# A change to a kernel

A Trainium2 kernel in Tile for eight cores. Each change is traced through the code before it is run; then its result is given, and at the end why.

## The inputs

From the reference program:

~~~python
kernel_name = 'mk_audio_tower_d1_tok_audfeat2048_r4_898000'
~~~

The reference program's inputs, by name, type and shape, before any split over the cores:

~~~text
x: bfloat16 [64, 750, 1]
L0_tok_W: bfloat16 [512, 128]
L0_tok_b: bfloat16 [512]
L0_attn_Wq: bfloat16 [512, 2048]
L0_attn_bq: bfloat16 [2048]
L0_attn_Wk: bfloat16 [512, 2048]
L0_attn_bk: bfloat16 [2048]
L0_attn_Wv: bfloat16 [512, 2048]
L0_attn_bv: bfloat16 [2048]
L0_attn_Wo: bfloat16 [2048, 512]
L0_attn_bo: bfloat16 [512]
L0_ffn_gate_w: bfloat16 [2816, 512]
L0_ffn_down_w: bfloat16 [512, 1408]
L0_ffn_gate_norm_w: bfloat16 [512]
L0_ffn_down_norm_w: bfloat16 [1408]
~~~

## The kernel

This version passes the check below.

~~~python
import concourse.bass as bass
from concourse import mybir
from concourse.libnrt import CoreAddress
from concourse.replica_groups import get_dma_mask_from_physical, logical_to_physical_core_id
BF = mybir.dt.bfloat16
F16 = mybir.dt.float16
F32 = mybir.dt.float32
ALU = mybir.AluOpType
ACT = mybir.ActivationFunctionType
AX = mybir.AxisListType
AXES = ("core_a", "core_b", "hbm")
NB = 8
T = 10
D = 512
H = 16
INTER = 1408
GC = 352
DC = 64
NEG = -1.0e30
SCALE = 1.0 / (128.0 ** 0.5)
M16 = 1536.0
M32 = 12582912.0
EPS = 1e-5
def input_shard_spec():
    return {
        "x": (AXES, None, None),
        "L0_attn_Wq": (None, AXES),
        "L0_attn_Wk": (None, AXES),
        "L0_attn_Wv": (None, AXES),
        "L0_attn_bv": (AXES,),
        "L0_attn_Wo": (AXES, None),
        "L0_ffn_gate_w": (AXES, None),
        "L0_ffn_down_w": (AXES, None),
    }
def kernel(tc, ins, outs):
    nc = tc.nc
    ET = mybir.EngineType
    with (
        tc.sbuf_pool(name="sb", bufs=1) as sb,
        tc.psum_pool(name="pf", bufs=1) as pf,
        tc.psum_pool(name="ps", bufs=4) as ps,
        tc.manual_schedule(engines={ET.PE, ET.Activation, ET.DVE, ET.Pool, ET.SP}),
    ):
        body(tc, nc, ins, outs, sb, pf, ps)
def body(tc, nc, ins, outs, sb, pf, ps):
    vec, act, pe, pool = nc.vector, nc.scalar, nc.tensor, nc.gpsimd
    out = outs[0].rearrange("b t d -> (b t) d")
    def bank(shape, dt=F32):
        return ps.tile(shape, dt, name="bank", tag="bank")
    def tile(shape, dt, name):
        return sb.tile(shape, dt, name=name)
    def row(name):
        return ins[name].rearrange("(o n) -> o n", o=1)
    def mm(o, lhsT, rhs, start, stop=True):
        pe.matmul(o, lhsT, rhs, start=start, stop=stop, skip_group_check=True)
    x8 = tile([NB, 750], BF, "x8")
    W = tile([128, 4, 128], BF, "W")
    bcol = tile([128, 4], BF, "bcol")
    bb = tile([1, 512], BF, "bb")
    Eb = tile([34, 514], BF, "Eb")
    Eall = Eb[0:32, :]
    wq = tile([128, 4, 256], BF, "wq")
    wk = tile([128, 4, 256], BF, "wk")
    gw = tile([128, 3, 512], BF, "gw")
    dwa = tile([64, 4, 256], BF, "dwa")
    dwb = tile([64, 4, 96], BF, "dwb")
    wv = tile([128, 4, 256], BF, "wv")
    wo = tile([128, 2, 512], BF, "wo")
    cbq = tile([128, 8, 256], BF, "cbq")
    cbk = tile([128, 8, 256], BF, "cbk")
    cv4 = tile([128, 2, 4], BF, "cv4")
    nc.vector.memset(cv4[:], 0.0)
    g1 = tile([96, 512], BF, "g1")
    g2a = tile([4, 256], BF, "g2a")
    g2m = tile([1, 4, 96], BF, "g2m")
    ld = nc.sync.dma_start
    act.dma_start(out=wq[:], in_=ins["L0_attn_Wq"].rearrange("(c d) n -> d c n", d=128))
    ld(out=W[:], in_=ins["L0_tok_W"].rearrange("(c d) p -> d c p", d=128))
    act.dma_start(out=bb[0:1, :], in_=row("L0_tok_b"))
    ld(out=x8[:], in_=ins["x"].rearrange("b s o -> b (s o)"))
    ld(out=bcol[:], in_=ins["L0_tok_b"].rearrange("(c d) -> d c", d=128))
    ld(out=gw[:, 0:2, :], in_=ins["L0_ffn_gate_w"][0:256, :].rearrange("(c d) n -> d c n", c=2))
    ld(out=gw[0:96, 2, :], in_=ins["L0_ffn_gate_w"][256:352, :])
    for t, n in ((wk, "L0_attn_Wk"), (wv, "L0_attn_Wv")):
        for c in range(2):
            sel = slice(2 * c, 2 * c + 2)
            ld(out=t[:, sel, :], in_=ins[n].rearrange("(c d) n -> d c n", c=4)[:, sel, :])
    ld(out=cv4[:].rearrange("p h j -> p (h j)")[:, 1:8:6], in_=ins["L0_attn_bv"].rearrange("(h d) -> d h", d=128))
    ld(out=Eb[33:34, 2:514], in_=row("L0_attn_bo"))
    act.preload_act_table(ACT.Exp)
    fillsrc = tile([128, 512], BF, "fillsrc")
    vec.memset(fillsrc[:], 0.0)
    mean_w = tile([128, 128], BF, "mean_w")
    vec.memset(mean_w[:], 1.0 / 512.0)
    ones = tile([2, 128], BF, "ones")
    vec.memset(ones[:], 1.0)
    ones32 = tile([128, 128], F32, "ones32")
    vec.memset(ones32[:], 1.0)
    wsum = tile([128, 4], F32, "wsum")
    vec.memset(wsum[:], 0.0)
    PT96 = tile([128, 3, 32], BF, "PT96")
    vec.memset(PT96[:], 0.0)
    PT80 = tile([128, 96], BF, "PT80")
    vec.memset(PT80[:], 0.0)
    st2 = tile([96, 2], F32, "st2")
    vec.memset(st2[:], 1.0)
    m16 = tile([128, 1], F32, "m16")
    vec.memset(m16[:], M16)
    nm16 = tile([128, 1], F32, "nm16")
    vec.memset(nm16[:], -M16)
    UT = [tile([128, 4, 96], BF, "UT%d" % i) for i in range(4)]
    for u in UT:
        vec.memset(u[:, :, 90:96], 0.0)
    wT = tile([34, 96], BF, "wT")
    vec.memset(wT[:], 1.0)
    R2 = tile([128, 90], BF, "R2")
    st2b = tile([96, 4, 32], BF, "st2b")
    vec.memset(st2b[:], 0.0)
    irep = tile([96, 32], F32, "irep")
    Pblk = tile([96, 3, 128], BF, "Pblk")
    vec.memset(Pblk[:], 0.0)
    onesb = tile([128, 1], BF, "onesb")
    vec.memset(onesb[:], 1.0)
    ident = tile([128, 128], BF, "ident")
    pool.memset(ident[:], 1.0)
    pool.affine_select(out=ident[:], in_=ident[:], pattern=[[-1, 128]], compare_op=ALU.is_equal,
                       fill=0.0, base=0, channel_multiplier=1)
    dTb = pf.tile([128, 12, DC], BF, name="dTp")
    dTp = dTb[:, 0:11, :]
    LB = [pf.tile([128, 512], F32, name="LB%d" % i) for i in range(2)]
    L = [b[0:96, 0:256].rearrange("p (h t) -> p h t", h=8) for b in LB]
    h2f = pf.tile([128, 512], F32, name="h2")
    h2 = h2f[0:96, :]
    H = [h2f[0:96, 2:258], LB[0][0:96, 256:384], LB[1][0:96, 256:384]]
    HA = [h2f[0:96, 0:258], H[1], H[2]]
    HS = [slice(0, 258), slice(258, 386), slice(386, 514)]
    HC = [slice(0, 256), slice(256, 384), slice(384, 512)]
    def warm(b, n):
        for _ in range(n):
            mm(b[0:96, 0:256], mean_w[:, 0:96], fillsrc[:, 0:256], True)
    Mq = tile([128, 256], BF, "Mq")
    Mk = tile([128, 256], BF, "Mk")
    cqrow = tile([128, 256], BF, "cqrow")
    ckrow = tile([128, 256], BF, "ckrow")
    Mqall = tile([128, 8, 256], BF, "Mqall")
    Mkall = tile([128, 8, 256], BF, "Mkall")
    wsgall = tile([128, 8, 3], F32, "wsgall")
    wsdall = tile([128, 8, 1], F32, "wsdall")
    Mvo = [tile([128, 514], BF, "Mvo%d" % i) for i in range(2)]
    for t in Mvo:
        nc.gpsimd.memset(t[:, 1:2], 0.0)
    Mvoall = [tile([128, 8, n], BF, "Mvoall%d" % i) for i, n in enumerate((514, 258, 256))]
    E4 = tile([4, 514], BF, "E4")
    nc.gpsimd.memset(E4[:, 1:2], 0.0)
    gT = [tile([128, 4, n], BF, "gT%d" % i) for i, n in enumerate((256, 96))]
    gall = [tile([128, 8, 4, 256], BF, "gall0"), tile([128, 4, 8, 96], BF, "gall1")]
    dT = tile([128, 11, DC], BF, "dT")
    dall = tile([128, 8, 11, DC], BF, "dall")
    finall = [tile([80, 8, n], BF, "finall%d" % i) for i, n in enumerate((256, 256))]
    shared = [Mqall[:], Mkall[:], cbq[0:97:32], cbk[0:97:32], wsgall[:], wsdall[:], Mvoall[0][:], Mvoall[1][:], Mvoall[2][:], Eall[:],
              gall[0][:], gall[1][:], dall[:], finall[0][:], finall[1][:]]
    with tc.collective(replica_groups=[list(range(8))], shared_outs=shared, sems=len(shared)) as cc:
        used = []
        def gather(dst, src, pat="R p f -> S p R f"):
            i = len(used)
            used.append(i)
            inc = cc.remote_dma_broadcast_einops(dst, src, remote_sem=cc.sems[i], repeat=pat)
            return lambda: cc.wait_inc(cc.sems[i], inc, acquire=[dst])
        ld(out=cbq[1:98:32], in_=ins["L0_attn_bq"].rearrange("(o r n) -> o r n", o=1, r=8).to_broadcast([4, 8, 256]))
        ld(out=cbk[1:98:32], in_=ins["L0_attn_bk"].rearrange("(o r n) -> o r n", o=1, r=8).to_broadcast([4, 8, 256]))
        kb2 = tile([80, 1], F32, "kb2")
        pool.memset(kb2[:], EPS * (EPS / 127.0) ** 2)
        mhalf = tile([128, 1], F32, "mhalf")
        pool.memset(mhalf[:], -0.5)
        mone = tile([128, 1], F32, "mone")
        pool.memset(mone[:], -1.0)
        w32 = tile([96, 8, 2, 2], BF, "w32")
        pool.memset(w32[:], 1.0)
        ident16 = tile([128, 128], F16, "ident16")
        pool.tensor_copy(ident16[:], ident[:])
        identf = tile([96, 96], F32, "identf")
        pool.tensor_copy(identf[:], ident[0:96, 0:96])
        repl = tile([32, 3, 32], BF, "repl")
        pool.tensor_copy(repl[:], ident[0:32, 0:32].unsqueeze(1).to_broadcast([32, 3, 32]))
        mask0 = tile([32, 32], BF, "mask0")
        pool.memset(mask0[:], NEG)
        for k in range(T):
            pool.affine_select(out=mask0[:], in_=mask0[:], pattern=[[-1, 32]], compare_op=ALU.not_equal,
                               fill=0.0, base=-3 * k, channel_multiplier=1)
        maskh = tile([32, 8, 32], BF, "maskh")
        pool.tensor_copy(maskh[:], mask0[:].unsqueeze(1).to_broadcast([32, 8, 32]))
        warm(h2, 8)
        mps = bank([128, 128])
        for c in range(4):
            mm(mps[:], mean_w[:], W[:, c, :], c == 0, c == 3)
        Wc = tile([128, 4, 129], BF, "Wc")
        for c in range(2):
            sel = slice(2 * c, 2 * c + 2)
            vec.tensor_tensor(out=Wc[:, sel, 0:128], in0=W[:, sel, :], in1=mps[:].unsqueeze(1).to_broadcast([128, 2, 128]),
                              op=ALU.subtract)
        wtp = bank([128, 4, 128], BF)
        for c in range(4):
            pe.transpose(wtp[:, c, :], W[:, c, :], ident[:])
        WT = tile([128, 514], BF, "WT")
        wts = tile([128, 1], F32, "wts")
        act.activation(out=WT[:, 2:514], in_=wtp[:].rearrange("p c d -> p (c d)"), func=ACT.Copy, accum_out=wts[:])
        xt = bank([128, T, NB], BF)
        for n in range(T):
            pe.transpose(xt[:, n, :], x8[:, 64 * n:64 * n + 128], ident[0:NB, 0:NB])
        vec.tensor_copy(PT96[:, 0:2, 0:30].rearrange("p g (n b) -> p g n b", b=3),
                        xt[:, :, 0:6].rearrange("p n (g b) -> p g n b", g=2))
        vec.tensor_copy(PT96[:, 2, 0:30].rearrange("p (n b) -> p n b", b=3)[:, :, 0:2], xt[:, :, 6:8])
        act.copy(PT80[:, 0:80].rearrange("p (b n) -> p n b", b=NB), xt[:])
        mq = bank([128, 256])
        for c in range(4):
            mm(mq[:], Wc[:, c, 0:128], wq[:, c, :], c == 0, c == 3)
        mpb = LB[1][:, 0:1]
        for c in range(4):
            mm(mpb, mean_w[:], bcol[:, c:c + 1], c == 0, c == 3)
        act.copy(Mq[:], mq[:])
        wait_Mq = gather(Mqall[:], Mq[:])
        pool.tensor_copy(Eb[32:33, 2:514], bb[0:1, :])
        mm(h2, PT96[:].rearrange("p g t -> p (g t)"), WT[:, 2:514], True, False)
        mm(h2, ones[0:1, 0:96], bb[0:1, :], False)
        def w_abs(r):
            vec.tensor_reduce(out=wsum[:, r:r + 1], in_=gw[:, r, :], axis=AX.X, op=ALU.add, apply_absolute_value=True)
        w_abs(0)
        vec.tensor_tensor(out=Wc[:, :, 128], in0=bcol[:], in1=mpb.to_broadcast([128, 4]), op=ALU.subtract)
        st = tile([96, 6], F32, "st")
        vec.bn_stats(out=st[:], in_=h2)
        mv1 = tile([96, 2], F32, "mv1")
        vec.bn_aggr(out=mv1[:], in_=st[:])
        vec.tensor_scalar(out=mv1[:, 1:2], in0=mv1[:, 1:2], scalar1=EPS, scalar2=None, op0=ALU.add)
        rstd = st2[:, 0:1]
        mk = bank([128, 256])
        for c in range(4):
            mm(mk[:], Wc[:, c, 0:128], wk[:, c, :], c == 0, c == 3)
        act.copy(Mk[:], mk[:])
        wait_Mk = gather(Mkall[:], Mk[:])
        pool.tensor_tensor(out=st2[:, 0:1], in0=mv1[:, 1:2], in1=mhalf[0:96, :], op=ALU.pow)
        w_abs(1)
        cqp = bank([128, 256])
        for c in range(4):
            mm(cqp[:], Wc[:, c, 128:129].to_broadcast([128, 128]), wq[:, c, :], c == 0)
        act.copy(cqrow[:], cqp[:])
        wait_cq = gather(cbq[0:97:32], cqrow[0:97:32])
        mvT = tile([128, 2, 128], BF, "mvT")
        def mv_mm(h):
            mv = bank([128, 129])
            for c in range(4):
                mm(mv[:], wv[:, c, 128 * h:128 * h + 128], Wc[:, c, :], c == 0, c == 3)
            act.copy(mvT[:, h, :], mv[:, 0:128])
            act.copy(cv4[:, h, 2 * h:2 * h + 1], mv[:, 128:129])
        mv_mm(0)
        mv_mm(1)
        ptok = bank([96, 128], BF)
        pe.transpose(ptok[:], PT96[:].rearrange("p g t -> p (g t)"), ident[:])
        ckp = bank([128, 256])
        for c in range(4):
            mm(ckp[:], Wc[:, c, 128:129].to_broadcast([128, 128]), wk[:, c, :], c == 0)
        act.copy(ckrow[:], ckp[:])
        Pn = tile([96, 128], BF, "Pn")
        vec.tensor_scalar(out=Pn[:], in0=ptok[:], scalar1=rstd, scalar2=None, op0=ALU.mult)
        pool.tensor_copy(wo[0:96, 0, 0:1], Pn[:, 0:1])
        for h in range(2):
            ld(out=wo[:, h, :], in_=ins["L0_attn_Wo"][128 * h:128 * h + 128, :])
        wait_ck = gather(cbk[0:97:32], ckrow[0:97:32])
        gabs = tile([96, 512], BF, "gabs")
        act.activation(out=gabs[:], in_=gw[0:96, 2, :], func=ACT.Abs, accum_out=wsum[0:96, 2:3])
        wait_wsg = gather(wsgall[:], wsum[:, 0:3])
        pool.memset(dwa[:, 0, 0:1], 0.0)
        pool.memset(dwb[:, 0, 0:1], 0.0)
        dwd = ins["L0_ffn_down_w"].rearrange("p (r n) -> p r n", r=4)
        ld(out=dwa[:], in_=dwd[:, :, 0:256])
        ld(out=dwb[:], in_=dwd[:, :, 256:352])
        ld(out=g1[:], in_=row("L0_ffn_gate_norm_w").to_broadcast([96, 512]))
        g2d = ins["L0_ffn_down_norm_w"].rearrange("(r n) -> r n", r=4)
        ld(out=g2a[:], in_=g2d[:, 0:256])
        ld(out=g2m[:], in_=g2d[:, 256:352].unsqueeze(0))
        bsum = tile([34, 1], F32, "bsum")
        bjunk = tile([34, 512], BF, "bjunk")
        act.activation(out=bjunk[32:34, :], in_=Eb[32:34, 2:514], func=ACT.Copy, accum_out=bsum[32:34, :])
        pool.tensor_copy(Eb[32:34, 0:1], bsum[32:34, :])
        pool.tensor_tensor(out=Eb[32:34, 1:2], in0=bsum[32:34, :], in1=Eb[32:34, 0:1], op=ALU.subtract)
        pool.tensor_copy(WT[:, 0:1], wts[:])
        pool.tensor_tensor(out=WT[:, 1:2], in0=wts[:], in1=WT[:, 0:1], op=ALU.subtract)
        bones = tile([96, 3, 32], BF, "bones")
        pool.memset(bones[:], 1.0)
        pool.affine_select(out=bones[:], in_=bones[:], pattern=[[-32, 3], [0, 32]], compare_op=ALU.is_ge,
                           fill=0.0, base=0, channel_multiplier=1)
        pool.affine_select(out=bones[:], in_=bones[:], pattern=[[32, 3], [0, 32]], compare_op=ALU.is_ge,
                           fill=0.0, base=31, channel_multiplier=-1)
        pool.memset(finall[0][:, 1:8, :], 0.0)
        vec.tensor_copy(st2b[:, :, 0:2], st2[:].unsqueeze(1).to_broadcast([96, 4, 2]))
        pnp = bank([128, 96], BF)
        pe.transpose(pnp[:], Pn[:], ident[0:96, 0:96])
        PnT = tile([128, 90], BF, "PnT")
        vec.tensor_copy(PnT[:].rearrange("p (g t) -> p g t", g=3), pnp[:].rearrange("p (g t) -> p g t", g=3)[:, :, 0:30])
        r2p = bank([128, 96], BF)
        pe.transpose(r2p[:], st2b[:].rearrange("p q j -> p (q j)"), ident[0:96, 0:96])
        vec.tensor_copy(R2[:].rearrange("p (g t) -> p g t", g=3), r2p[:].rearrange("p (g t) -> p g t", g=3)[:, :, 0:30])
        vec.tensor_reduce(out=irep[:], in_=ident[0:96, 0:96].rearrange("p (g j) -> p j g", g=3), axis=AX.X, op=ALU.add)
        dg = tile([96, 32], BF, "dg")
        vec.tensor_scalar(out=dg[:], in0=irep[:], scalar1=rstd, scalar2=None, op0=ALU.mult)
        for g in range(3):
            vec.tensor_copy(Pblk[32 * g:32 * g + 32, g, :], Pn[32 * g:32 * g + 32, :])
        def mean_abs(wait, allt, n, name, P, sp):
            wait()
            k = allt.shape[1] * allt.shape[2]
            sp = sp[:, 0:k]
            pe.matmul(sp, ones32[:, 0:P], allt[:].rearrange("p r j -> p (r j)"), start=True, stop=True, skip_group_check=True)
            junk = tile([P, k], F32, name + "j")
            m = tile([P, 1], F32, name + "m")
            act.activation(out=junk[:], in_=sp, func=ACT.Identity, scale=1.0 / n, accum_out=m[:])
            inv = tile([P, 1], F32, name + "i")
            pool.tensor_scalar(out=m[:], in0=m[:], scalar1=EPS, scalar2=None, op0=ALU.max)
            pool.tensor_tensor(out=inv[:], in0=m[:], in1=mone[0:P, :], op=ALU.pow)
            return m, inv
        warm(LB[0], 2)
        wait_Mq()
        Q = tile([128, 3, 160, 3], BF, "Q")
        K = tile([128, 2, 8, 90], BF, "K")
        Qv = Q[:].rearrange("p g (n k) b -> p k (g n) b", k=16)
        qb = [bank([128, 4, 90]) for _ in range(4)]
        for blk in range(16):
            mm(qb[blk // 4][:, blk % 4, :], Mqall[:, blk // 2, 128 * (blk % 2):128 * (blk % 2) + 128], PnT[:], blk % 4 == 0, False)
        wait_cq()
        for k in range(4):
            for b4 in range(4):
                r, o = 2 * b4 + k // 2, 128 * (k % 2)
                mm(qb[b4][:, k, :], cbq[32 * b4:32 * b4 + 2, r, o:o + 128], R2[32 * b4:32 * b4 + 2, :], False)
        for b4 in range(4):
            src = qb[b4][:].rearrange("p k (m b) -> p k m b", b=3)
            (vec.tensor_copy, act.copy)[b4 % 2](Qv[:, 4 * b4:4 * b4 + 4], src)
        wait_Mk()
        kb = [b[:, 0:360].rearrange("p (k n) -> p k n", k=4) for b in (LB[0], LB[1], h2f)] + [bank([128, 4, 90])]
        for b4 in range(4):
            for k in range(4):
                mm(kb[b4][:, k, :], Mkall[:, 4 * (b4 % 2) + k, 128 * (b4 // 2):128 * (b4 // 2) + 128], PnT[:], k == 0, False)
        wait_ck()
        for k in range(4):
            for b4 in range(4):
                mm(kb[b4][:, k, :], cbk[32 * b4:32 * b4 + 2, 4 * (b4 % 2) + k, 128 * (b4 // 2):128 * (b4 // 2) + 128],
                   R2[32 * b4:32 * b4 + 2, :], False)
        def k_ev(b4, e):
            e(K[:, b4 // 2, 4 * (b4 % 2):4 * (b4 % 2) + 4, :], kb[b4][:])
        k_ev(0, vec.tensor_copy)
        k_ev(1, act.copy)
        wait_Mvo, mvb = [], []
        def mvo(h):
            b = bank([128, 512])
            mm(b[:], mvT[:, h, :], wo[:, h, :], True)
            mvb.append(b)
        def mvo_ev(h):
            with nc.allow_low_precision(reason="the row sum travels as a weight column"):
                act.activation(out=Mvo[h][:, 2:514], in_=mvb[h][:], func=ACT.Copy, accum_out=Mvo[h][:, 0:1])
        def mvo_ag(k):
            src = Mvo[0][:] if k == 0 else Mvo[1][:, (0, 258)[k - 1]:(258, 514)[k - 1]]
            wait_Mvo.append(gather(Mvoall[k][:], src))
        mvo(0)
        mvo_ev(0)
        mvo_ag(0)
        k_ev(2, vec.tensor_copy)
        k_ev(3, act.copy)
        wmg, wig = mean_abs(wait_wsg, wsgall, 2.0 * INTER * D, "g", 128, bank([128, 512]))
        gq = tile([128, 3, 512], F16, "gq")
        def blk(a, b, k):
            if k < 8:
                return a[:, k % 4, 128 * (k // 4):128 * (k // 4) + 128]
            return b.rearrange("p r n -> p (r n)")[:, 128 * (k - 8):128 * (k - 8) + 128]
        for i in range(2):
            if i:
                for kc in range(11):
                    pe.transpose(dTp[:, kc, :], blk(dwa[:], dwb[:], kc), ident[0:64, 0:64])
            mm(L[i], repl[:].rearrange("p g j -> p (g j)"), maskh[:], True, False)
            for r in range(8):
                h = 2 * r + i
                for g in range(3):
                    mm(L[i][32 * g:32 * g + 30, r, 0:30], Q[:, g, h * T:h * T + T, :].rearrange("p t b -> p (t b)"),
                       K[:, i, r, 30 * g:30 * g + 30], False)
        gcp = dTb[:, 11, :]
        for b in range(2):
            pe.transpose(gcp[:, 4 * b:4 * b + 4], g2a[:, 128 * b:128 * b + 128], ident[0:4, 0:4])
        for m in range(3):
            pe.transpose(gcp[:, 8 + 2 * m:9 + 2 * m], g2m[:].rearrange("o r q -> o (r q)")[:, 128 * m:128 * m + 128], ident[0:1, 0:1])
        mx = tile([96, 2, 8], F32, "mx")
        Ds = [tile([96, 4, 32], F32, "Ds%d" % i) for i in range(4)]
        Ex = [tile([96, 4, 32], BF, "Ex%d" % i) for i in range(4)]
        sm = tile([96, 2, 8], F32, "sm")
        A = [tile([96, 4, 32], BF, "A%d" % i) for i in range(4)]
        AT = [tile([96, 4, 32], BF, "AT%d" % i) for i in range(4)]
        wtmp = tile([96, 2, 8, 32], F32, "wtmp")
        wred = tile([96, 2, 8], F32, "wred")
        rbc = tile([96, 32], BF, "rbc")
        ub = [None] * 4
        wait_g = [None, None]
        vt, ac = vec.tensor_copy, act.copy
        def sl(ch):
            return ch // 2, slice(4 * (ch % 2), 4 * (ch % 2) + 4)
        def s_max(ch):
            i, s = sl(ch)
            vec.tensor_reduce(out=mx[:, i, s], in_=L[i][:, s, :], axis=AX.X, op=ALU.max)
        def s_exp(ch, m=True):
            i, s = sl(ch)
            if m:
                s_max(ch)
            vec.tensor_tensor(out=Ds[ch][:], in0=L[i][:, s, :], in1=mx[:, i, s].unsqueeze(2).to_broadcast([96, 4, 32]), op=ALU.subtract)
            act.activation(out=Ex[ch][:], in_=Ds[ch][:], func=ACT.Exp, scale=SCALE)
        def s_norm(ch):
            i, s = sl(ch)
            vec.tensor_reduce(out=sm[:, i, s], in_=Ex[ch][:], axis=AX.X, op=ALU.add)
            vec.reciprocal(out=sm[:, i, s], in_=sm[:, i, s])
            (pool if ch < 3 else vec).tensor_tensor(out=A[ch][:], in0=Ex[ch][:], op=ALU.mult,
                                                    in1=sm[:, i, s].unsqueeze(2).to_broadcast([96, 4, 32]))
        def s_t(ch):
            vec.transpose(out=AT[ch][:].rearrange("p h t -> p (h t)"), in_=A[ch][:].rearrange("p h t -> p (h t)"))
        def s_w(ch):
            i, s = sl(ch)
            pool.tensor_tensor(out=wtmp[:, i, s], in0=A[ch][:], in1=rbc[:].unsqueeze(1).to_broadcast([96, 4, 32]), op=ALU.mult)
        def u_mm(ch):
            ub[ch] = bank([128, 3, 4, 30])
            for g in range(3):
                mm(ub[ch][:, g], Pblk[:, g, :], AT[ch][:, :, 0:30].rearrange("p h (n b) -> p h b n", b=3), g == 0)
        def u_ev(ch, parts):
            lo = 0
            for e, n in parts:
                e(UT[ch][:, lo:lo + n, 0:90].rearrange("p h (g j) -> p h g j", g=3),
                  ub[ch][:, :, lo:lo + n, :].rearrange("p g h j -> p h g j"))
                lo += n
        def o_mm(ch, ks=range(4), half=None, js=range(3)):
            i, s = sl(ch)
            for k in ks:
                if half is None:
                    for j in js:
                        mm(HA[j], UT[ch][:, k, :], Mvoall[0][:, s.start + k, HS[j]], False, False)
                else:
                    o = max(half - 1, 0) * 128
                    n = (258, 128, 128)[half]
                    mm(HA[half], UT[ch][:, k, :], Mvoall[1 + (half > 0)][:, s.start + k, o:o + n], False, False)
        def w_red(i):
            vec.tensor_reduce(out=wred[:, i], in_=wtmp[:, i], axis=AX.X, op=ALU.add)
            vec.tensor_copy(w32[:, :, i, 0], wred[:, i, :])
        gtp = [None, None]
        def gate_t(j, bs=range(2)):
            if 0 in bs:
                gtp[j] = bank([128, 4, (256, 96)[j]], F16)
            for b in bs:
                for kc in range(4):
                    if j == 0:
                        pe.transpose(gtp[0][:, kc, 128 * b:128 * b + 128], gq[:, b, kc * 128:kc * 128 + 128], ident16[:])
                    elif b == 0:
                        pe.transpose(gtp[1][:, kc, :], gq[0:96, 2, kc * 128:kc * 128 + 128], ident16[0:96, 0:96])
        def gate_ev(j, kc=slice(0, 4)):
            act.activation(out=gT[j][:, kc], in_=gtp[j][:, kc], func=ACT.Sign, bias=nm16[:])
        def gate_ag(j):
            wait_g[j] = gather(gall[j][:], gT[j][:], ("R p c f -> S p R c f", "R p c f -> S p c R f")[j])
        def gate_q(lo, n, P=128, e=pool):
            e.tensor_scalar(out=gq[0:P, lo:lo + n, :], in0=gw[0:P, lo:lo + n, :], scalar1=wig[0:P, :], scalar2=M16,
                               op0=ALU.mult, op1=ALU.add)
        s_exp(0)
        mvo(1)
        e4 = bank([4, 512])
        for h in range(2):
            mm(e4[:], cv4[:, h, :], wo[:, h, :], h == 0, h == 1)
        fb = bank([128, 512])
        warm(fb, 2)
        rbp = fb[0:96, 0:32]
        mm(rbp, bones[:].rearrange("p g j -> p (g j)"), dg[:], True)
        s_exp(1)
        dabs = tile([128, 11, DC], BF, "dabs")
        act.activation(out=dabs[:], in_=dTp, func=ACT.Abs, accum_out=wsum[:, 3:4])
        mvo_ev(1)
        for j in range(2):
            mm(HA[j], PT80[:], WT[:, HS[j]], True, False)
        s_norm(0)
        gate_q(1, 1)
        wait_wsd = gather(wsdall[:], wsum[:, 3:4])
        mvo_ag(1)
        mvo_ag(2)
        s_exp(2)
        act.copy(rbc[:], rbp)
        s_norm(1)
        s_t(0)
        gate_q(0, 1, e=vec)
        s_max(3)
        u_mm(0)
        gate_t(0)
        u_ev(0, [(vt, 4)])
        with nc.allow_low_precision(reason="the row sum travels as a weight column"):
            act.activation(out=E4[:, 2:514], in_=e4[:], func=ACT.Copy, accum_out=E4[:, 0:1])
        s_exp(3, False)
        gate_ev(0, slice(0, 1))
        s_t(1)
        wait_Mvo[0]()
        o_mm(0, [0], js=range(2))
        mm(HA[2], PT80[:], WT[:, HS[2]], True, False)
        o_mm(0, [0], js=[2])
        u_mm(1)
        u_ev(1, [(ac, 4)])
        gate_ev(0, slice(1, 4))
        o_mm(0, range(1, 4))
        wait_E = gather(Eall, E4[:], "R p f -> S (R p) f")
        s_w(0)
        s_norm(2)
        s_norm(3)
        s_w(1)
        s_t(2)
        s_t(3)
        w_red(0)
        o_mm(1, range(2))
        u_mm(2)
        u_ev(2, [(vt, 4)])
        u_mm(3)
        u_ev(3, [(ac, 4)])
        o_mm(1, range(2, 4))
        s_w(2)
        s_w(3)
        gate_ag(0)
        pool.memset(finall[1][:, 1:8, :], 0.0)
        gate_q(2, 1, 96)
        act.preload_act_table(ACT.Silu)
        w_red(1)
        g2f = tile([128, 11, 80], BF, "g2f")
        vec.tensor_copy(g2f[:, 8:11, :], gcp[:, 8:14:2].unsqueeze(2).to_broadcast([128, 3, 80]))
        wait_Mvo[1]()
        o_mm(2, half=0)
        wtp2 = bank([32, 96], BF)
        pe.transpose(wtp2[:], w32[:].rearrange("p r i j -> p (r i j)"), ident[0:96, 0:96])
        vec.tensor_copy(wT[0:32, 0:90].rearrange("p (g b n) -> p g b n", g=3, b=3),
                        wtp2[:].rearrange("p (g t) -> p g t", g=3)[:, :, 0:30].rearrange("p g (n b) -> p g b n", b=3))
        vec.tensor_copy(g2f[:, 0:8, :], gcp[:, 0:8].unsqueeze(2).to_broadcast([128, 8, 80]))
        o_mm(3, half=0)
        wait_E()
        mm(HA[0], wT[:], Eb[:, HS[0]], False)
        K1 = (EPS / 127.0) ** 2
        KV = (1.0 + EPS) * K1 / D
        m2 = tile([96, 1], F32, "m2")
        vec.tensor_scalar(out=m2[:], in0=HA[0][:, 0:1], scalar1=HA[0][:, 1:2], scalar2=1.0 / D, op0=ALU.add, op1=ALU.mult)
        y1 = tile([96, 513], F32, "y1")
        YS = [slice(0, 256), slice(257, 385), slice(385, 513)]
        ss = tile([96, 3], F32, "ss")
        vj = tile([96, 512], BF, "vj")
        def y_of(j):
            vec.scalar_tensor_tensor(out=y1[:, YS[j]], in0=H[j], scalar=m2[:], in1=g1[:, HC[j]], op0=ALU.subtract,
                                     op1=ALU.mult)
        def v_of(j):
            act.activation(out=vj[:, HC[j]], in_=H[j], func=ACT.Square, scale=-(KV ** 0.5), bias=mkv[:], accum_out=ss[:, j:j + 1])
        y_of(0)
        mkv = tile([96, 1], F32, "mkv")
        vec.tensor_scalar(out=mkv[:], in0=m2[:], scalar1=KV ** 0.5, scalar2=None, op0=ALU.mult)
        wmd, wid = mean_abs(wait_wsd, wsdall, 1.0 * INTER * D, "d", 128, bank([128, 512]))
        v_of(0)
        vec.tensor_reduce(out=y1[:, 256:257], in_=y1[:, 0:256], axis=AX.X, op=ALU.max, apply_absolute_value=True)
        wmgc = tile([96, 1], F32, "wmgc")
        pool.tensor_scalar(out=wmgc[:], in0=wmg[0:96, :], scalar1=EPS / 127.0, scalar2=None, op0=ALU.mult)
        q0 = tile([96, 1], F32, "q0")
        pool.tensor_scalar(out=q0[:], in0=ss[:, 0:1], scalar1=EPS * EPS * K1, scalar2=None, op0=ALU.add)
        wait_Mvo[2]()
        for ch, k in ((2, 0), (2, 1), (2, 2), (2, 3), (3, 0)):
            for j in (1, 2):
                o_mm(ch, [k], half=j)
        for j in (1, 2):
            mm(H[j], wT[:], Eb[:, HS[j]], False)
        for j in (1, 2):
            o_mm(3, range(1, 4), half=j)
        v_of(1)
        y_of(2)
        y_of(1)
        v_of(2)
        a1 = tile([96, 1], F32, "a1")
        vec.tensor_reduce(out=a1[:], in_=y1[:, 256:513], axis=AX.X, op=ALU.max, apply_absolute_value=True)
        pool.tensor_tensor(out=q0[:], in0=ss[:, 1:2], in1=q0[:], op=ALU.add)
        q1c = tile([96, 1], F32, "q1c")
        pool.tensor_tensor(out=q1c[:], in0=ss[:, 2:3], in1=q0[:], op=ALU.add)
        pool.tensor_tensor(out=q1c[:], in0=q1c[:], in1=mhalf[0:96, :], op=ALU.pow)
        gate_t(1)
        gate_ev(1)
        dz = tile([128, 11, DC], F16, "dz")
        act.activation(out=dz[:], in_=dTp, func=ACT.Identity, scale=wid[:], bias=m16[:])
        gate_ag(1)
        ag = tile([96, 1], F32, "ag")
        f1 = tile([96, 1], F32, "f1")
        ra1 = tile([96, 1], F32, "ra1")
        vec.reciprocal(out=ra1[:], in_=a1[:])
        wq1 = tile([96, 1], F32, "wq1")
        vec.tensor_scalar(out=wq1[:], in0=a1[:], scalar1=wmgc[:], scalar2=1.0 / 127.0, op0=ALU.mult, op1=ALU.mult)
        vec.scalar_tensor_tensor(out=ag[:], in0=wq1[:], scalar=q1c[:], in1=wmgc[:], op0=ALU.mult, op1=ALU.max)
        vec.scalar_tensor_tensor(out=f1[:], in0=ra1[:], scalar=127.0, in1=q1c[:], op0=ALU.mult, op1=ALU.min)
        xq = tile([96, 512], F16, "xq")
        xT = tile([128, 4, 96], BF, "xT")
        wb = bank([128, 512])
        warm(wb, 11)
        agp = bank([128, 96])
        pe.matmul(agp[:], ag[:].to_broadcast([96, 128]), identf[:], start=True, stop=True, skip_group_check=True)
        agb = tile([128, 96], F32, "agb")
        act.copy(agb[:], agp[:])
        act.activation(out=dT[:], in_=dz[:], func=ACT.Sign, bias=nm16[:])
        wait_d = gather(dall[:], dT[:], "R p c f -> S p R c f")
        xp = []
        for j in range(2):
            js = slice(256 * j, 256 * j + 256)
            vec.tensor_scalar(out=xq[:, js], in0=y1[:, 257 * j:257 * j + 256], scalar1=f1[:], scalar2=M16, op0=ALU.mult, op1=ALU.add)
            xp.append(bank([128, 2, 96], F16))
            for c in range(2):
                pe.transpose(xp[j][:, c, :], xq[:, 256 * j + 128 * c:256 * j + 128 * c + 128], ident16[0:96, 0:96])
        for j in range(2):
            vec.scalar_tensor_tensor(out=xT[:, 2 * j:2 * j + 2, :], in0=xp[j][:], scalar=-M16,
                                     in1=agb[:].unsqueeze(1).to_broadcast([128, 2, 96]), op0=ALU.add, op1=ALU.mult)
        hh = tile([128, 11, 80], BF, "hh")
        y2 = tile([128, 11, 80], BF, "y2")
        sq = tile([128, 11, 80], BF, "sq")
        mxv = tile([128, 3, 80], BF, "mxv")
        h2s = tile([96, 512], F32, "h2s")
        for j in range(3):
            act.copy(h2s[:, HC[j]], H[j])
        stages = ((0, 2), (2, 3), (5, 3), (8, 2), (10, 1))
        sgs, yps = [None] * 5, [None] * 5
        ssq = h2f[0:80, 0:1]
        def g_mm(st_):
            k0, n = stages[st_]
            if k0 in (0, 8):
                wait_g[k0 // 8]()
            pp = []
            for u in range(2):
                p = bank([128, n, 80])
                for c in range(4):
                    for i in range(n):
                        k = k0 + i
                        mm(p[:, i, :], blk(gall[0][:, 4 * u:4 * u + 4, c, :], gall[1][:, c, 4 * u:4 * u + 4, :], k), xT[:, c, 0:80], c == 0 and i == 0, c == 3)
                if u == 0:
                    sgs[st_] = tile([128, n, 80], F32, "sg%d" % st_)
                    act.activation(out=sgs[st_][:], in_=p[:], func=ACT.Silu)
                yps[st_] = p
        def g_sel(st_):
            return slice(stages[st_][0], stages[st_][0] + stages[st_][1])
        def g_hh(st_):
            vec.tensor_tensor(out=hh[:, g_sel(st_), :], in0=sgs[st_][:], in1=yps[st_][:], op=ALU.mult)
        def g_sq(st_):
            act.activation(out=sq[:, g_sel(st_), :], in_=hh[:, g_sel(st_), :], func=ACT.Square)
        def g_y(st_, e=vec):
            sel = (slice(None), g_sel(st_), slice(None))
            e.tensor_tensor(out=y2[sel], in0=hh[sel], in1=g2f[sel], op=ALU.mult)
        def g_ss(st_):
            for i in range(stages[st_][1]):
                k = stages[st_][0] + i
                mm(ssq, sq[:, k, :], onesb[:], k == 0, k == 10)
        def g_mx(i, lo, hi):
            vec.tensor_reduce(out=mxv[:, i, :], in_=y2[:, lo:hi, :].rearrange("p k t -> p t k"), axis=AX.X, op=ALU.max,
                              apply_absolute_value=True)
        g_mm(0)
        g_mm(1)
        g_hh(0)
        g_sq(0)
        g_y(0)
        g_mx(0, 0, 2)
        g_mm(2)
        g_hh(1)
        g_sq(1)
        g_y(1)
        g_mx(1, 2, 5)
        vec.tensor_tensor(out=mxv[:, 0, :], in0=mxv[:, 0, :], in1=mxv[:, 1, :], op=ALU.max)
        g_ss(0)
        g_mm(3)
        g_hh(2)
        g_y(2)
        g_mx(2, 5, 8)
        g_ss(1)
        g_sq(2)
        g_mm(4)
        g_hh(3)
        g_sq(3)
        g_y(3)
        vec.tensor_tensor(out=mxv[:, 0, :], in0=mxv[:, 0, :], in1=mxv[:, 2, :], op=ALU.max)
        g_hh(4)
        g_sq(4)
        g_y(4)
        g_ss(2)
        g_ss(3)
        mt = bank([80, 4, 128], BF)
        for i, v in enumerate((y2[:, 8, :], y2[:, 9, :], mxv[:, 0, :], y2[:, 10, :])):
            pe.transpose(mt[:, i, :], v, ident[:])
        g_ss(4)
        warm(LB[1], 8)
        vpre = tile([80, 1], F32, "vpre")
        K2 = (EPS / 127.0) ** 2
        act.activation(out=vpre[:], in_=ssq, func=ACT.Identity, scale=K2 / INTER, bias=kb2[:])
        pwi = tile([80, 1], F32, "pwi")
        pool.tensor_tensor(out=pwi[:], in0=vpre[:], in1=mhalf[0:80, :], op=ALU.pow)
        a2 = tile([80, 1], F32, "a2")
        vec.tensor_reduce(out=a2[:], in_=mt[:], axis=AX.XY, op=ALU.max, apply_absolute_value=True)
        f2 = tile([80, 1], F32, "f2")
        vec.reciprocal(out=a2[:], in_=a2[:])
        vec.scalar_tensor_tensor(out=f2[:], in0=a2[:], scalar=127.0, in1=pwi[:], op0=ALU.mult, op1=ALU.min)
        fbc = bank([128, 80])
        pe.matmul(fbc[:], f2[:].to_broadcast([80, 128]), identf[0:80, 0:80], start=True, stop=True, skip_group_check=True)
        warm(LB[1], 5)
        hT = tile([128, 11, 80], BF, "hT")
        hs = tile([128, 11, 80], F32, "hs")
        ops = [bank([80, 256]), bank([80, 256])]
        fbs = tile([128, 80], F32, "fbs")
        def q_s(lo, hi, e=vec, fb=fbc):
            e.tensor_tensor(out=hs[:, lo:hi, :], in0=y2[:, lo:hi, :], in1=fb[:].unsqueeze(1).to_broadcast([128, hi - lo, 80]),
                              op=ALU.mult)
        def q_r(lo, hi):
            vec.tensor_scalar(out=hT[:, lo:hi, :], in0=hs[:, lo:hi, :], scalar1=M32, scalar2=-M32, op0=ALU.add, op1=ALU.add)
        def d_mm(j, lo, hi):
            for c in range(lo, hi):
                mm(ops[j][:], hT[:, c, :], dall[:, 4 * j:4 * j + 4, c, :], c == 0, c == 10)
        q_s(0, 1)
        q_s(1, 3)
        q_r(0, 1)
        q_r(1, 3)
        q_s(3, 5)
        q_s(5, 7)
        act.copy(fbs[:], fbc[:])
        q_s(9, 11, pool, fbs)
        q_r(3, 5)
        q_r(5, 7)
        q_s(7, 9)
        q_r(7, 9)
        q_r(9, 11)
        ad = tile([80, 1], F32, "ad")
        rf2 = tile([80, 1], F32, "rf2")
        wmdc = tile([80, 1], F32, "wmdc")
        vec.tensor_scalar(out=wmdc[:], in0=wmd[0:80, :], scalar1=EPS / 127.0, scalar2=None, op0=ALU.mult)
        vec.reciprocal(out=rf2[:], in_=f2[:])
        vec.tensor_scalar(out=ad[:], in0=rf2[:], scalar1=pwi[:], scalar2=wmdc[:], op0=ALU.mult, op1=ALU.mult)
        wait_d()
        d_mm(0, 0, 3)
        d_mm(1, 0, 3)
        d_mm(0, 3, 11)
        ov = out.rearrange("(r i) d -> i r d", r=8)
        for j in range(2):
            if j:
                d_mm(1, 3, 11)
            vec.scalar_tensor_tensor(out=finall[j][:, 0, :], in0=ops[j][:], scalar=ad[:],
                                     in1=h2s[0:80, 256 * j:256 * j + 256], op0=ALU.mult, op1=ALU.add)
        base = len(used)
        for arm in tc.SwitchCoreId([mybir.EngineType.Pool]):
            rank = arm.logical % 8
            def phys(r):
                return logical_to_physical_core_id(arm.logical - rank + r, arm.node_id_4)
            if rank == 0:
                inc = sum(get_dma_mask_from_physical(phys(r), phys(0)).bit_count() for r in range(1, 8))
                for j in range(2):
                    cc.wait_inc(cc.sems[base + j], inc, acquire=[finall[j][:, 1:8, :]])
            else:
                to = CoreAddress.from_physical(phys(0))
                mask = get_dma_mask_from_physical(phys(rank), phys(0))
                for j in range(2):
                    cc.remote_dma(finall[j][:, rank, :], finall[j][:, 0, :], remote_sem=cc.sems[base + j],
                                  pid=to.pnc, routing_id=to.rid, dma_engine_mask=mask)
        for j in range(2):
            (nc.sync, nc.scalar)[j].dma_start(out=ov[:, :, 256 * j:256 * j + 256], in_=finall[j][:])
~~~

## The check

Each version is built for the chip and then run in the instruction-level simulator with its race detector on. The run must end, and the outputs must be finite and agree with the reference within bounds. A version can fail by a data race, a semaphore race, a deadlock, NaN or inf, wrong values, a read of memory that it has not written, or a refusal by the build. The simulator fills memory that was never written with NaN and refuses most reads of bytes that still belong to an earlier tile. Tile gives a tile its slot at its first write; tiles of one tag take their slots in the order in which the code first writes them, while other ready work may be reordered; a deadlock over slots is found when the kernel is built.

## Change 1, to the kernel above

~~~diff
--- before.py
+++ after.py
@@ -656,28 +656,28 @@
         g_mm(2)
         g_hh(1)
         g_sq(1)
-        g_y(1)
+        g_y(1, pool)
+        g_ss(0)
+        g_hh(2)
+        g_mm(3)
+        g_sq(2)
         g_mx(1, 2, 5)
-        vec.tensor_tensor(out=mxv[:, 0, :], in0=mxv[:, 0, :], in1=mxv[:, 1, :], op=ALU.max)
-        g_ss(0)
-        g_mm(3)
-        g_hh(2)
+        pool.tensor_tensor(out=mxv[:, 0, :], in0=mxv[:, 0, :], in1=mxv[:, 1, :], op=ALU.max)
         g_y(2)
-        g_mx(2, 5, 8)
         g_ss(1)
-        g_sq(2)
         g_mm(4)
         g_hh(3)
         g_sq(3)
-        g_y(3)
-        vec.tensor_tensor(out=mxv[:, 0, :], in0=mxv[:, 0, :], in1=mxv[:, 2, :], op=ALU.max)
+        g_mx(2, 5, 8)
         g_hh(4)
         g_sq(4)
+        g_y(3)
         g_y(4)
+        vec.tensor_tensor(out=mxv[:, 0, :], in0=mxv[:, 0, :], in1=mxv[:, 2, :], op=ALU.max)
         g_ss(2)
         g_ss(3)
         mt = bank([80, 4, 128], BF)
-        for i, v in enumerate((y2[:, 8, :], y2[:, 9, :], mxv[:, 0, :], y2[:, 10, :])):
+        for i, v in enumerate((y2[:, 8, :], y2[:, 9, :], y2[:, 10, :], mxv[:, 0, :])):
             pe.transpose(mt[:, i, :], v, ident[:])
         g_ss(4)
         warm(LB[1], 8)
~~~

### Trace

1. The diff, in order.
   - `g_y(1, pool)`: the multiply writing `y2[:, 2:5, :]` moves from DVE to Pool; it reads `hh` and `g2f` in SBUF.
   - `g_ss(0)` moves before `g_hh(2)`, which moves before `g_mm(3)`; `g_sq(2)` comes earlier; `g_mx(1, 2, 5)` comes later.
   - The first `mxv` combine moves to Pool.
   - `g_mx(2, 5, 8)` moves after `g_sq(3)`; `g_y(3)` moves after `g_sq(4)`; the second combine moves after `g_y(4)`.
   - The four transposes into `mt` swap sources 2 and 3. The tag "bank" has 4 slots.

2. Does Pool touch PSUM in `g_y(1, pool)`? The operands are `hh[sel]`, `y2[sel]`, `g2f[sel]`, all `sb` tiles in BF. `g2f` is written by two vec copies from `gcp` long before. Pool is legal here, and `op=ALU.mult` already runs on Pool in `s_w`. The combine reads and writes `mxv`, an SBUF BF tile [128, 3, 80]; ALU.max with `tensor_tensor` on Pool is the new item. Pool already runs `tensor_scalar` with ALU.max in `mean_abs`, on F32. The Trainium skill's GPSIMD page treats elementwise add, mul and max as slower there, with no refusal of max.

3. Slots of "bank". Each `g_mm` takes two banks, u=0 and u=1. Stage order of first writes remains 0, 1, 2, 3, 4, since `g_mm` calls keep their order. Banks by stage: 0 takes a, b; 1 takes c, d; 2 reuses a, b; 3 reuses c, d; 4 reuses a, b. Before `g_mm(2)`, the reader of b is `g_hh(0)`, already earlier in the code. Before `g_mm(3)`, c is read by Silu of stage 1 and d by `g_hh(1)`, both earlier. Before `g_mm(4)`, a is read by Silu of stage 2 and b by `g_hh(2)`, now earlier still. `mt` takes c after Silu 3. `fbc` takes d after `g_hh(3)`, which is in the code before it. `ops` then take a and b, after Silu 4 and `g_hh(4)`.

4. Does a fixed program order per engine produce a cycle? `manual_schedule` covers all five engines. PE order becomes mm2, ss0, mm3, ss1, mm4, ss2, ss3, mt transposes, ss4. ss0 needs `g_sq(0)` on ACT, issued after Silu 0 and Silu 1, before Silu 2. No dependence on mm3. ACT order: Silu2, sq1, Silu3, sq2, Silu4, sq3, sq4. `g_sq(2)` follows `g_mm(3)`, and needs `g_hh(2)`.

5. DVE order: hh1, hh2, mx1, y2, hh3, mx2, hh4, y3, y4, combine 2. `g_hh(2)` needs mm2 and Silu 2, both issued before it. mx1 waits for Pool's y1, which waits only for hh1. Pool's combine waits for mx0 and mx1; DVE's combine 2 waits for Pool's combine. Pool's earlier queue ends with `pool.tensor_tensor` for `q1c` and the remote sends; none waits for later DVE work. `wait_g[1]` and the collective triggers precede these. No cycle is found.

6. Does every `mx` read written `y2`? `g_mx(1, 2, 5)` reads 2:5 after `g_y(1, pool)`. `g_mx(2, 5, 8)` reads 5:8 after `g_y(2)`. Chunks 8, 9, 10 come from `g_y(3)` (8:10) and `g_y(4)` (10:11), both before the transposes. The combine of slots 0 and 1 follows mx0 and mx1; combine 2 follows mx2. So `mxv[:, 0, :]` covers 0:8 at the end. The result of the maximum is unchanged.

7. Is the cross-engine hand-over of `y2` and `mxv` ordered? Tile tracks these tiles and emits semaphores, so DVE's read of Pool's write waits. The Pool page's warning about cores reading another core's partitions does not arise: both Pool operations are partition-wise, and the combine's inputs are DVE's.

8. `ssq` is `h2f[0:80, 0:1]`, whose first matmul k=0 has start true, clearing bits of the bank. Between start and ss4 nothing else writes `h2f`; `warm(LB[1], 8)` uses another bank. The sums keep k order 0 to 10: ss0, ss1, ss2, ss3, ss4. `act.copy(h2s[:, HC[j]], H[j])` reads `h2f` before, in ACT order ahead of Silu 0, and the tracked write-after-read covers ss0.

9. The `mt` swap: `a2` reduces over `AX.XY`, so slot order does not matter. Transposing `y2[:, 10, :]` third needs `g_y(4)`, issued before. Pool's product rounds to BF as DVE's does, after an fp32 multiply.

10. Weighing: operands are legal, order is acyclic, bank reuse keeps its readers earlier in code. The riskiest new access is DVE's `g_mx(1, 2, 5)` on Pool's `y2[:, 2:5, :]`, closed by its place after `g_y(1, pool)` in tracked tiles. The remaining doubt is Pool's max on BF. The forecast is a pass.

Verdict before the run: it passes the check (chance of passing: 90 in 100).

### Result

The version was refused by the build.

~~~text
AssertionError: tensor_tensor on nc.gpsimd: max with in0 dt.bfloat16, in1 dt.bfloat16 and out dt.bfloat16 has no Pool-engine datapath: with a floating-point out the Pool engine runs only pow, or add, subtract and mult on floating-point inputs (neuron-cc: NCC_IBIR766 "the Pool engine only supports pow/add/subtract/mult for float TensorTensor", or NCC_IXCG966 / NCC_IXCG083 when in0 is a 32- or 64-bit integer); use nc.vector.tensor_tensor
~~~

## Trying a fix

The message refuses a `tensor_tensor` on `nc.gpsimd` with op max, where in0, in1 and out are all bfloat16: with a floating-point out, Pool runs only pow, add, subtract and mult. The line is the first `mxv` combine, `pool.tensor_tensor(out=mxv[:, 0, :], in0=mxv[:, 0, :], in1=mxv[:, 1, :], op=ALU.max)`, since `mxv` is a BF tile; the change moved it from `vec` to `pool`. Step 2 left this open by pointing at `mean_abs`, but that is `tensor_scalar` with a scalar, another instruction. The other line moved to Pool, `g_y(1, pool)`, multiplies BF by BF, which the message allows, and no other printed Pool `tensor_tensor` uses max. A repair has to run this max on an engine that has it. Putting only this combine back on `vec`, at its new place, keeps the rest of the change.

~~~diff
--- before.py
+++ after.py
@@ -663,5 +663,5 @@
         g_sq(2)
         g_mx(1, 2, 5)
-        pool.tensor_tensor(out=mxv[:, 0, :], in0=mxv[:, 0, :], in1=mxv[:, 1, :], op=ALU.max)
+        vec.tensor_tensor(out=mxv[:, 0, :], in0=mxv[:, 0, :], in1=mxv[:, 1, :], op=ALU.max)
         g_y(2)
         g_ss(1)
~~~

The kernel ran this same max on `vec` before the change, so the refusal goes. In its new place the combine follows `g_mx(1, 2, 5)` on DVE and precedes the second combine, so slots 0 to 2 of `mxv` still merge. Bank order is unchanged, with 4 slots and every reader earlier in the code. The remaining risk is a fault behind the refusal, in `g_y(1, pool)` or the reordered stages; none is visible, which weighs for a pass. Chance of passing: 93 in 100.

The patched version passed the check.

The run confirms that the build accepts the program once this maximum is back on `vec`, and that the check then passes; the patched version was not run on a chip. The patch cures the fault for the check. It gives up one part of the change, the combine on Pool. No other printed place needs mending. The reordered stages and `g_y(1, pool)` passed together, so neither was tested alone.

## Why change 1 failed

The message gives the rule that decides the case: the operations that Pool has for a `tensor_tensor` with a floating-point output do not include max. The builder asserts when it reaches the instruction, before any question of order or timing arises. In the kernel before the change both `mxv` combines stood on `vec`, and that engine choice protected them.

On a chip. The build refuses this version, so no program exists and nothing reaches a chip.

The trace in hindsight. Step 2 went wrong. It singled out "ALU.max with `tensor_tensor` on Pool is the new item" and then accepted it on the strength of another instruction with another dtype. It also read a remark on the speed of elementwise max on GPSIMD as if it were permission.

The printed kernel offered a hint: each Pool `tensor_tensor` in it uses mult, pow, add or subtract, while each `tensor_tensor` with ALU.max is on `vec`. Those lines do not prove the rule, but they showed that no line supported the new pairing.

Step 10 kept "Pool's max on BF" as a remaining doubt, yet named the ordered read by `g_mx(1, 2, 5)` as the riskiest access. The findings on slots and queue order are consistent with the patched version, which keeps every move except the combine on Pool.

Two details of the trace are wrong without affecting the result. Step 1 says that `g_ss(0)` moves before `g_hh(2)`, but it already stood before it. It moves ahead of `g_mx(1, 2, 5)`, and `g_hh(2)` moves ahead of `g_mm(3)`. Step 5 says that `wait_g[1]` precedes the Pool work, but `g_mm(3)` calls it after `g_y(1, pool)`. The call only declares a count, on which this core's later accesses to the gathered buffer wait; it holds no engine, so no cycle follows from it.

To carry over. When an elementwise operation moves from the Vector engine to Pool, check the exact triple of instruction, ALU operation and dtype: with a floating-point output, a `tensor_tensor` on Pool takes only pow, or add, subtract and mult on floating-point inputs. A `tensor_scalar` with the same operation is no evidence for it.
